# A change to a kernel

A Trainium2 kernel in raw Bass. Each change is traced through the code before it is run; then its result is given, and at the end why.

## The inputs

From the reference program:

~~~python
kernel_name = 'mk_lm_tower_d1_tok_ids512_r4_9efc51'
~~~

The reference program's inputs, by name, type and shape:

~~~text
x: int32 [32, 128]
itok_BS_0_21: int32 [32, 128]
L0_tok_W_embed: float32 [22, 128]
L0_tok_W_proj: float32 [128, 128]
L0_tok_b_proj: float32 [128]
L0_tok_W_gap: float32 [256]
L0_tok_b_gap: float32 [1]
L0_attn_Wq: float32 [8, 16]
L0_attn_Wk: float32 [8, 16]
L0_attn_Wv: float32 [8, 16, 16]
L0_attn_Wm: float32 [128, 128]
L0_ffn_Wg: float32 [128, 8]
L0_ffn_W: float32 [8, 128, 512]
L0_ffn_V: float32 [8, 128, 512]
L0_ffn_W2: float32 [8, 512, 128]
~~~

## The kernel

This version passes the check below. Parts that the changes do not touch are left out, as marked.

~~~python
import concourse.bass as bass
from concourse import mybir
from contextlib import ExitStack
def tower(nc, tok_x, tok_y, we_t, w_proj, b_proj, w_gap, b_gap, iota66, wqk_pl, wv_bd, w_m, w_g, w_up, v_up, w_down,
          eye, below, head_mask, row_consts, rank8, region0, out):
    f32 = mybir.dt.float32
    i32 = mybir.dt.int32
    ALU = mybir.AluOpType
    ACT = mybir.ActivationFunctionType
    AX = mybir.AxisListType
    NB, T, E = 32, 128, 128
    NV = we_t.shape[1]
    H = T // 2
# ... lines 14 to 21 left out
    RING = 3 * ROWS
# ... lines 23 to 29 left out
    with ctx:
# ... lines 31 to 34 left out
        def sem(name):
            return ctx.enter_context(nc.semaphore(name))
# ... lines 37 to 40 left out
        NX, F = 8, 512
        FC = F // 128
        NH, HD = 8, 16
        NQ = NB // 4
        TILES = 2 * NB * T // 128 + NX - 1
        HALF = NB // 2
        EARLY = 2 * HALF * T // 128 - NX + 1
        START, UNROLLED = NB + 1, 40
        TABLE_AT, PADS_AT = HALF + 13, 30
        ROW = E + 2
        YR = 16
        MORE = 3 * NB // 4
# ... lines 53 to 64 stand in the diff
        xd_dram = nc.dram_tensor("xd_dram", (NX * REG + 128, ROW), f32).ap()
        y_dram = nc.dram_tensor("y_dram", (2 * NB * T, E), f32).ap()
        fr, bf16 = mybir.dt.float32r, mybir.dt.bfloat16
        V3 = 3 * NV
        wet_sb = sb("wet_sb", [E, NV])
        wproj_sb = sb("wproj_sb", [E, E])
        bproj_sb = sb("bproj_sb", [E, 1])
        wgap_sb = sb("wgap_sb", [E, 2])
        bgap_sb = sb("bgap_sb", [128, 1])
        iota_sb = sb("iota_sb", [V3, 1])
# ... lines 75 to 80 left out
        h1 = thf
# ... lines 82 to 87 left out
        mask_sb = sb("mask_sb", [128, NH])
# ... lines 89 to 94 left out
        tili = sb("tili", [128, 4, TILES + 8], i32)
# ... lines 96 to 126 left out
        raw_below = al("raw_below", [128, 128])
        tokid = al("tokid", [128, NB, 2], i32)
        bgap2 = al("bgap2", [128, 1])
        zt = al("zt", [E, NV])
        gm = al("gm", [NV, NV + 2])
        gpart = al("gpart", [NV, 3, NV], bf16)
        upart = al("upart", [NV, 3, 2], bf16)
        gleft = al("gleft", [NV, 2, NV])
        uleft = al("uleft", [NV, 2, 2])
        sums4 = al("sums4", [T, 4, NB])
        thr = al("thr", [T, NB, T])
# ... lines 138 to 144 stand in the diff
        stage = [sb(f"stage{k}", [128, F]) for k in range(2)]
        x1 = [sb(f"x1{k}", [T, 4, T]) for k in range(2)]
        xn = [sb(f"xn{k}", [T, 4, T]) for k in range(2)]
        xnt = [sb(f"xnt{k}", [128, 512]) for k in range(2)]
        rden = sb("rden", [128, T])
        heads_sb = sb("heads_sb", [128, 4, T])
        ybuf = sb("ybuf", [T, YR, T])
        ont = [sb(f"ont{k}", [128, 5 * T]) for k in range(2)]
        x3t = sb("x3t", [128, 512])
        sq = [sb(f"sq{k}", [128, 1024]) for k in range(3)]
# ... lines 155 to 158 left out
        qk_k = sb("qk_k", [128, 128])
        qs = [sb(f"qs{k}", [128, 128], fr) for k in range(2)]
        kx = [sb(f"kx{k}", [128, 1024], fr) for k in range(2)]
        va = [sb(f"va{k}", [128, 4, NH, 2 * HD]) for k in range(2)]
# ... lines 163 to 174 left out
        mn = sb("mn", [128, 3, NH])
# ... lines 176 to 185 left out
        tilesf = sb("tilesf", [128, TILES])
        tilf = sb("tilf", [128, 2, TILES])
# ... lines 188 to 197 left out
        yrow = [ybuf[:, k, :] for k in range(YR)]
# ... lines 199 to 201 left out
        dest = sb("dest", [128, YR], i32)
        rowgate = sb("rowgate", [128, YR])
        of_pt = [pt[k // 2][:, 512 * (k % 2):512 * (k % 2) + 512].rearrange("p (b j) -> p b j", j=T) for k in range(4)]
        of_h = [h0q[0][:, :, :], h0q[1][:, :, :], gb[0][:, :, :], xf[:, :, :]]
        ya = [of_pt[q % 4] for q in range(NQ)]
        yb = [of_h[q % 4] for q in range(NQ)]
# ... lines 208 to 246 left out
        s_wv = sem("s_wv")
# ... lines 248 to 268 left out
        s_qk = sem("s_qk")
        s_kx = sem("s_kx")
# ... lines 271 to 273 left out
        s_p = sem("s_p")
        s_ptp = sem("s_ptp")
        s_pta = sem("s_pta")
        s_ptd = sem("s_ptd")
        s_o = sem("s_o")
# ... lines 279 to 297 left out
        s_counts = sem("s_counts")
        s_padw = sem("s_padw")
        s_xr = [sem(f"s_xr{k}") for k in range(4)]
        s_xc = sem("s_xc")
        s_xcp = sem("s_xcp")
        s_up = sem("s_up")
        s_silu = sem("s_silu")
        s_hid = sem("s_hid")
        s_dn = sem("s_dn")
        s_y = sem("s_y")
# ... lines 308 to 313 stand in the diff
        def need(eng, s, n):
            if n > 0:
                eng.wait_ge(s, n)
        def twos(a, b):
            return bass.AP(tensor=a.tensor, offset=a.offset, ap=[a.ap[0], [b.offset - a.offset, 2], [2, H]])
        def linear(r, c):
            return XP[:, r, 2 * c + 1:2 * c + 2]
        def linear_row(r):
            return twos(linear(r, 0), linear(r, 1))
        def cells(t, s, lo, hi):
# ... lines 324 to 338 left out
        def beside(a, b):
            return bass.AP(tensor=a.tensor, offset=a.offset,
# ... lines 341 to 367 left out
        def pair(piece, n, ahead):
            if 0 <= n + ahead < NB:
                piece(n + ahead)
        def quad(piece, n, ahead):
            if (n + ahead) % 4 == 0 and 0 <= n + ahead < NB:
                piece((n + ahead) // 4)
        BACK = dict(moments=(7, 11, 15, 19, 23, 28, 36, 43), roots=(8, 12, 16, 20, 24, 28, 37, 44),
                    norms=(9, 13, 17, 22, 26, 30, 39, 46), turned=(10, 14, 18, 23, 27, 31, 40, 47),
                    inputs=(11, 15, 19, 24, 28, 32, 41, 48), logits=(13, 17, 21, 25, 29, 36, 43, 50),
                    first=(14, 18, 22, 26, 33, 37, 44, 51), second=(14, 18, 22, 26, 34, 38, 45, 52),
# ... lines 378 to 384 stand in the diff
        for group, step in ((6, 50), (7, 59)):
            SENDS.update({(step + i, 0): (group, i // 2, i % 2) for i in range(8)})
        SENT_AT = [max(n for n, half in SENDS if SENDS[n, half][0] == q) + 1 for q in range(NQ)]
        def back(piece, n, at):
            if n in BACK[at]:
                piece(BACK[at].index(n))
        def pta(n):
            return n + (n + 1) // 2
        def ptd(n):
            return n // 2
        def at_tile(k):
            return slice(k, k + 1) if isinstance(k, int) else bass.ds(k, 1)
        def round_of(k, c):
            return 16 * (k // 4 + 1) if isinstance(k, int) else (k - c) * 4 + 16
        def sent_rows(k, w):
            return 16 * (k // YR + 1) if isinstance(k, int) else k - w + 16
        def over(a, n):
            return bass.AP(tensor=a.tensor, offset=a.offset, ap=[a.ap[0], a.ap[1], [0, n]])
        def each(a, n):
            return bass.AP(tensor=a.tensor, offset=a.offset, ap=[a.ap[0], [0, n], a.ap[1]])
        def store_rows(eng, c, first, end, gauge=True, linear=True, last=False):
            for h in range(2):
# ... lines 407 to 411 left out
                for d in range(2):
                    lanes = slice(64 * h + 32 * d, 64 * h + 32 * d + 32)
                    rows = M[lanes, at:at + hi - lo, 1:H + 1] if d else N[lanes, lo % RING:lo % RING + hi - lo, :]
                    if gauge:
                        eng.dma_start(lane_rows(g_dram, d, h, lo, hi), rows).then_inc(s_glst if last else s_lst[c], 16)
# ... lines 417 to 422 left out
        def copied(i, rows):
            return 4 * i + sum(a < rows for a in PARTS[i][:-1])
# ... lines 425 to 428 left out
        def _(sp):
# ... lines 430 to 432 left out
            for k in range(2):
                half = slice(NB * T // 2 * k, NB * T // 2 * (k + 1))
                sp.dma_start(tokx[:, half], tok_x[half].partition_broadcast(V3)).then_inc(s_tokx[k], 16)
# ... lines 436 to 462 left out
            def gauge_rows(first, end):
                sp.wait_ge(s_gauge, STEPS - ROWS + end)
                store_rows(sp, BLKS - 1, first, end, linear=False, last=True)
# ... lines 466 to 491 left out
            def load_gauge(q):
# ... lines 493 to 497 left out
                b = slice(4 * q, 4 * q + 4)
                sp.dma_start(h0q[q % 2][:], g_dram[0, b].rearrange("b i j -> i b j")).then_inc(s_ldq[q % 2], 16)
                sp.dma_start(gb[q % 2][:], g_dram[1, b].rearrange("b i j -> i b j")).then_inc(s_ldq[q % 2], 16)
            def load_linear(q):
# ... lines 502 to 504 left out
                b = slice(4 * q, 4 * q + 4)
                sp.dma_start(xf[:], x_dram[0, b].rearrange("b i j -> i b j")).then_inc(s_ldx, 16)
                sp.dma_start(xb[:], x_dram[1, b].rearrange("b i j -> i b j")).then_inc(s_ldx, 16)
            def load_weights(c):
                kind, e = c // NX, c % NX
                need(sp, s_sq, c - 3)
                sp.dma_start((wup, vup)[kind][:, e, :], (w_up, v_up)[kind][e]).then_inc(s_wu, 16)
# ... lines 512 to 523 left out
            def pad(e):
                sp.wait_ge(s_counts, 1)
                row = sp.value_load(tili[0:1, 2, e:e + 1], min_val=0, max_val=NX * REG)
                sp.dma_start(xd_dram[bass.ds(row, 128), :], padt[:]).then_inc(s_padw, 16)
# ... lines 528 to 531 left out
            def load(k, c):
                row = sp.value_load(tili[0:1, 0, bass.ds(k, 1)] if not isinstance(k, int) else tili[0:1, 0, k:k + 1],
# ... lines 534 to 537 left out
                sp.dma_start(xrow[c], xd_dram[bass.ds(row, 128), :]).then_inc(s_xr[c], 16)
            rows_sent(HALF // 4, 1)
            for k in range(UNROLLED):
                if k == EARLY:
                    rows_sent(MORE // 4, 2)
                load(k, k % 4)
                if 0 <= k - PADS_AT < NX:
                    pad(k - PADS_AT)
            y = y_dram.rearrange("(k b t) e -> k t b e", k=2, t=T)
            def read_back(q):
                b = slice(4 * q, 4 * q + 4)
                if q >= NQ // 2:
                    sp.wait_ge(s_fin, 2 * (q - NQ // 2) + 2)
                sp.dma_start(ya[q], y[0][:, b, :]).then_inc(s_yl[q], 16)
# ... lines 552 to 558 stand in the diff
                    sp.wait_ge(s_ys[w], 16 * len(range(w, tiles, YR)))
            for k in range(UNROLLED, TILES):
                if k == MIDDLE:
                    rows_sent(NQ, 3)
                    sp.wait_ge(s_padw, 16 * (NX + 1))
                load(k, k % 4)
                if k in (HALF_READ, MORE_READ):
                    rows_back(HALF_DONE if k == HALF_READ else MORE_DONE)
                if k in READ_AT:
                    read_back(READ_AT[k])
                if k in STORE_AT:
                    store_out(STORE_AT[k])
# ... lines 571 to 577 stand in the diff
        @block.tensor
        def _(pe):
            pe.wait_ge(s_in, 16 * 6)
            nc.tensor.matmul(ps[:, 0, 0:NV], wproj_sb[:], wet_sb[:], start=True, stop=True).then_inc(s_small, 1)
            pe.wait_ge(s_smallv, 1)
            pe.wait_ge(s_in, 16 * 6)
            nc.tensor.matmul(ps[0:NV, 1, 0:NV], zt[:], zt[:], start=True, stop=True)
            nc.tensor.matmul(ps[0:NV, 1, NV:NV + 2], zt[:], wgap_sb[:], start=True, stop=True).then_inc(s_small, 1)
            pe.wait_ge(s_smallv, 2)
            pe.wait_ge(s_oh, 1)
            for q in range(NQ):
# ... lines 589 to 601 left out
            for b in range(NB):
                of_b = slice(b * T, b * T + T)
# ... lines 604 to 620 left out
                for k in range(4):
                    m = nc.tensor.transpose(ps[:, 0, T * k:T * k + T], xn[q % 2][:, k, :], eye_sb[:])
                m.then_inc(s_xntp, 1)
            def project(q):
                r = q % 2
                pe.wait_ge(s_xnt, q + 1)
                need(pe, s_msk, q - 4)
                for k in range(4):
                    m = nc.tensor.matmul(ps[32 * k:32 * k + 32, 2, 0:T], wqk_sb[:], xnt[r][:, T * k:T * k + T],
                                         start=True, stop=True)
                m.then_inc(s_qkp, 1)
# ... lines 632 to 638 stand in the diff
                                         start=True, stop=True)
                m.then_inc(s_d, 1)
            def turn_and_attend(n):
                turned = n - 1
                q, k = turned // 4, turned % 4
                if n < NB:
                    pe.wait_ge(s_p, n + 1)
                    need(pe, s_pta, pta(n))
                    need(pe, s_ptd, ptd(n))
                if n > 0:
                    need(pe, s_pta, pta(n))
# ... lines 650 to 655 left out
                if n < NB:
                    for h in range(NH):
                        last = nc.tensor.transpose(ps[:, 5 + h // 4, T * (h % 4):T * (h % 4) + T],
                                                   sq[n % 3][:, T * h:T * h + T], eye_sb[:])
                    last.then_inc(s_ptp, 1)
                if n > 0:
                    for h in [*range(0, NH, 2), *range(1, NH, 2)]:
# ... lines 663 to 666 left out
                    for h in [*range(0, NH, 2), *range(1, NH, 2)]:
# ... lines 668 to 670 left out
                    m.then_inc(s_o, 1)
# ... lines 672 to 677 left out
            def merge(q):
                pe.wait_ge(s_on, q + 1)
                for k in range(4):
                    c = slice(T * k, T * k + T)
# ... lines 682 to 690 left out
            def gate_logits(q):
                pe.wait_ge(s_x3t, q + 1)
                pe.wait_ge(s_qk, min(q + 5, NQ))
# ... lines 694 to 699 left out
            def ranks(q):
# ... lines 701 to 703 left out
                for j in range(4):
                    of_batch = msk[:, j, :]
                    m = nc.tensor.matmul(ps[:, 2, 320 + NX * (j + 1):320 + NX * 5], ones_sb[:],
                                         bass.AP(tensor=of_batch.tensor, offset=of_batch.offset,
                                                 ap=[of_batch.ap[0], [0, 4 - j], of_batch.ap[1]]), start=False, stop=(j == 3))
                m.then_inc(s_rkp, 1)
            def column(k, c):
                pe.wait_ge(s_xr[c], round_of(k, c))
                if not (isinstance(k, int) and k < 1):
                    pe.wait_ge(s_xc, k)
                nc.tensor.transpose(ps[:, 6, 0:T], xrow[c][:, 0:E], eye_sb[:]).then_inc(s_xcp, 1)
# ... lines 715 to 721 stand in the diff
                    for n in range(FC):
                        m = nc.tensor.matmul(ps[:, 3 + half, T * n:T * n + T], w[:, T * n:T * n + T], xcol[c % 2],
                                             start=True, stop=True)
                    m.then_inc(s_up, 1)
            def down(k, c, e):
                pe.wait_ge(s_hid, k + 1)
                if k >= 1:
                    pe.wait_ge(s_y, k)
                for n in range(FC):
                    m = nc.tensor.matmul(ps[:, 7, 0:E], hid[c % 2][:, T * n:T * n + T],
                                         wdn[:, bass.ds(e, 1), n, :].rearrange("p e n -> p (e n)"),
# ... lines 733 to 769 left out
            for k in range(UNROLLED, TILES + 1):
                if k < TILES:
                    up(k, k % 4)
                if k + 1 < TILES:
# ... lines 774 to 777 left out
        def _(act):
# ... lines 779 to 781 left out
            for dst, src in ((wqk_sb[:], wqk_pl), (raw_v[:], wv_bd), (raw_m[:], w_m),
                             (wg_sb[:], w_g), (eye_sb[:], eye), (raw_below[:], below), (mask_sb[:], head_mask),
# ... lines 784 to 807 left out
            nc.scalar.activation(bass.AP(tensor=of_ones.tensor, offset=of_ones.offset,
                                         ap=[of_ones.ap[0], of_ones.ap[1], [2, H]]),
                                 bass.AP(tensor=ones.tensor, offset=ones.offset, ap=[ones.ap[0], [0, 6], [1, H]]),
# ... lines 811 to 826 left out
            def to_right_half(i, e):
                of_m, of_x = edge_rows(e)
                if of_m is not None:
                    act.wait_ge(s_row, i * ROWS + of_m)
                    m, m_to = M[0:64, slot_of(i, of_m), H:H + 1], M[64:128, slot_of(i, of_m + SKEW), 0:1]
                if of_x is not None:
                    act.wait_ge(s_lin, i * ROWS + of_x)
                    x, x_to = linear(of_x, H)[0:64], linear(of_x + SKEW, 0)[64:128]
                if of_m is not None and of_x is not None:
                    edge(beside(m_to, x_to), beside(m, x))
                elif of_m is not None:
# ... lines 838 to 874 left out
            def root_second(q):
                if BACK['roots'][q] >= START:
# ... lines 877 to 882 left out
            def values(q):
                need(act, s_o, 4 * q - 4)
# ... lines 885 to 887 left out
                nc.scalar.activation(bass.AP(tensor=v.tensor, offset=v.offset,
                                             ap=[v.ap[0], [4 * HD, 2 * NH], [3 * HD, 2], [1, HD]]),
                                     xn[q % 2][:].rearrange("p b (c j d) -> p (b c) j d", j=2, d=HD),
                                     ACT.Copy).then_inc(s_va, 1)
            def qk_high(q):
                act.wait_ge(s_qkp, q + 1)
                need(act, s_qk, q)
                nc.scalar.activation(qk_hi[:], ps[:, 2, 0:T], ACT.Copy).then_inc(s_qkh, 1)
            def square(n):
                act.wait_ge(s_d, n + 1)
                need(act, s_ptp, n - 2)
                nc.scalar.activation(sq[n % 3][:], ps[:, 3:5, :].rearrange("p a n -> p (a n)"),
                                     ACT.Square, scale=1.0 / HD ** 0.25).then_inc(s_sq, 1)
            def exponentials(n):
                act.wait_ge(s_mn, n + 1)
                for h in range(NH):
                    v = sq[n % 3][:, T * h:T * h + T]
                    m = nc.scalar.activation(v, v, ACT.Exp, bias=mn[:, n % 3, h:h + 1], scale=-1.0)
                m.then_inc(s_p, 1)
            def turned(n):
                act.wait_ge(s_ptp, n + 1)
                need(act, s_o, n - 1)
# ... lines 910 to 912 left out
            def numerators(q):
                act.wait_ge(s_o, 4 * q + 4)
# ... lines 915 to 927 left out
            def columns(k, c):
                act.wait_ge(s_xcp, k + 1)
                if not (isinstance(k, int) and k < 2):
                    act.wait_ge(s_up, 2 * k - 2)
                nc.scalar.activation(xcol[c % 2], ps[:, 6, 0:T], ACT.Copy).then_inc(s_xc, 1)
            def silu(k, c):
                act.wait_ge(s_up, 2 * k + 1)
                if not (isinstance(k, int) and k < 2):
                    act.wait_ge(s_hid, k - 1)
                nc.scalar.activation(act_up[c % 2], ps[:, 3, :], ACT.Silu).then_inc(s_silu, 1)
            def gated(k, w):
                act.wait_ge(s_dn, k + 1)
                act.wait_ge(s_dest, k + 1)
                if not (isinstance(k, int) and k < YR):
                    act.wait_ge(s_ys[w], sent_rows(k, w) - 16)
                nc.scalar.activation(yrow[w], ps[:, 7, 0:E], ACT.Copy, scale=rowgate[:, w:w + 1]).then_inc(s_y, 1)
            def gate_weights_of(k):
                if k in (0, EARLY, MIDDLE):
# ... lines 946 to 963 stand in the diff
                    tile_begins(k, k % 4)
                pair(square, n, 2)
                front(root_first, n, 'norms')
                front(qk_high, n, 'keys')
                front(tokens_high, n, 'high')
                front(posterior, n, 'exps')
                pair(exponentials, n, 1)
                pair(turned, n, 0)
                quad(numerators, n, -4)
                back(root_second, n, 'roots')
                back(inputs, n, 'inputs')
                quad(values, n, 2)
# ... lines 976 to 993 stand in the diff
            pool.wait_ge(s_pad0, 1)
            pool.memset(padt[:, E:E + 1], float(2 * NB * T)).then_inc(s_pad0, 1)
            pool.iota(tili[:, 3, 0:TILES], [[1, TILES]], base=0, channel_multiplier=0)
            pool.memset(ones_sb[:], 1.0).then_inc(s_consts, 1)
            pool.iota(tokid[:], [[T, NB], [NB * T, 2]], base=0, channel_multiplier=1).then_inc(s_consts, 1)
            pool.memset(M[:, :, 0:1], NEG)
            pool.memset(XP[:, :, 1:2], X0)
            pool.memset(XP[:, 0, 2:PAIRS], X0)
            pool.memset(spread_sb[:], 0.0)
            pool.memset(ones_f[:], 1.0).then_inc(s_init, 1)
# ... lines 1004 to 1020 left out
            def differences(s):
# ... lines 1022 to 1024 left out
                pool.tensor_tensor(C3[:, k, :, :].rearrange("p (r d) c -> p r d c", d=2),
                                   bass.AP(tensor=m.tensor, offset=m.offset, ap=[m.ap[0], [H + 1, 2], [1, 2], [1, H]]),
                                   bass.AP(tensor=n.tensor, offset=n.offset, ap=[n.ap[0], [0, 2], [0, 2], [1, H]]),
# ... lines 1028 to 1040 left out
            pool.wait_ge(s_const, 16 * 10)
            for k in range(4):
                eye = eye_sb[:, 2 * k:2 * k + 1]
                of_heads = bass.AP(tensor=eye.tensor, offset=eye.offset, ap=[eye.ap[0], [32, 4], [1, 2], [0, HD]])
                m = pool.tensor_copy(heads_sb[:, k, :].rearrange("p (c j d) -> p c j d", j=2, d=HD), of_heads)
            m.then_inc(s_consts, 1)
            def send(n, half):
                if (n, half) not in SENDS:
                    return
                q, k, j = SENDS[n, half]
                if q < NQ // 2 - 1 and half == 0:
# ... lines 1052 to 1057 stand in the diff
                    pool.wait_ge(s_y, n - START - 1)
                pool.wait_ge(s_slot, q + 1)
                pool.wait_ge(s_x3c, q + 1)
                pool.wait_ge(s_pay, q + 1)
                pool.indirect_dma_start(xd_dram, bass.IndirectOffsetOnAxis(slot[:, q, j, k:k + 1], 0),
                                        pay[q % 3][:, k, j, :], None).then_inc(s_sc[2 * k + j], 16)
            def inputs_normed(q):
                pool.wait_ge(s_hs, q + 1)
                for k in range(4):
                    m = pool.tensor_scalar(h1[:, 4 * q + k, :], h0q[q % 2][:, k, :], hs[:, q % 2, 0, k:k + 1],
                                           hs[:, q % 2, 1, k:k + 1], ALU.mult, ALU.add)
                m.then_inc(s_hx, 1)
# ... lines 1070 to 1077 stand in the diff
            def sent(q):
                if q + 2 >= NQ:
                    return
                for k in range(8):
# ... lines 1082 to 1091 stand in the diff
            for n in STEPS_OF_ATTENTION:
                front(keys_of_heads, n, 'keys')
# ... lines 1094 to 1104 stand in the diff
                scatter(k, k % YR)
        @block.vector
        def _(dve):
            chain = [0]
            def link(ins):
                chain[0] += 1
                ins.then_inc(s_dv, 1)
                dve.wait_ge(s_dv, chain[0])
            V_ = nc.vector
            dve.wait_ge(s_small, 1)
            V_.tensor_scalar(zt[:], ps[:, 0, 0:NV], bproj_sb[:, 0:1], None, ALU.add).then_inc(s_smallv, 1)
# ... lines 1116 to 1128 left out
            for k in range(2):
                half = slice(NB * T // 2 * k, NB * T // 2 * (k + 1))
                dve.wait_ge(s_tokx[k], 16)
                V_.tensor_scalar(ohx[:, half], tokx[:, half], iota_sb[:, 0:1], None, ALU.is_equal).then_inc(s_oh, 1)
# ... lines 1133 to 1137 left out
            link(V_.tensor_scalar(bgap2[:], bgap_sb[:], -2.0, None, ALU.mult))
            dve.wait_ge(s_small, 3)
            of_tokens = ps[:, 0, 0:3 * NB]
            V_.tensor_reduce(sums4[:], bass.AP(tensor=of_tokens.tensor, offset=of_tokens.offset,
                                               ap=[of_tokens.ap[0], [0, 4], [3, NB], [1, 3]]), AX.X, ALU.add).then_inc(s_sums, 1)
            dve.wait_ge(s_small, 4)
            V_.tensor_scalar(n2a[:], ps[:, 0, T:T + 1], -2.0 / T, bgap2[:, 0:1], ALU.mult, ALU.add).then_inc(s_gap, 1)
# ... lines 1145 to 1153 left out
            for i in range(BLKS):
# ... lines 1155 to 1161 left out
                def weigh(k):
# ... lines 1163 to 1167 left out
                    nc.vector.tensor_tensor(twos(u[:, 0:1], u[:, 1:2]), linear_row(k), weights_of(i * ROWS + k)[:, 0:2, ::2],
                                            ALU.mult).then_inc(s_weigh, 1)
# ... lines 1170 to 1180 left out
                def sum_of_row(k):
# ... lines 1182 to 1187 left out
                    nc.vector.tensor_tensor_scan(XP[:, k + 1, 2:PAIRS], weights_of(s)[:, 2, :], U[:, k % 2, :], linear(k + 1, 0),
                                                 ALU.mult, ALU.add).then_inc(s_lin, 1)
# ... lines 1190 to 1198 left out
                if i < BLKS - 1:
                    def from_row(t, r):
                        a = t[:, slot_of(i, ROWS) + r, :]
                        return bass.AP(tensor=a.tensor, offset=a.offset, ap=[a.ap[0], [1, H + 2]])
                    def from_linear(r):
                        a = linear(r, 0)
                        return bass.AP(tensor=a.tensor, offset=a.offset, ap=[a.ap[0], [2, H + 2]])
# ... lines 1206 to 1210 left out
                    nc.vector.tensor_scalar(te[:], ye[:], -float(X0_BITS), LN2 / ONE, ALU.add, ALU.mult).then_inc(s_ren, 1)
# ... lines 1212 to 1216 left out
            ends = slice(64, 96)
# ... lines 1218 to 1223 left out
            link(V_.tensor_scalar(tz[ends, :], yz[ends, :], -float(X0_BITS), LN2 / ONE, ALU.add, ALU.mult))
# ... lines 1225 to 1227 left out
            V_.scalar_tensor_tensor(zdiag[ends, :],
                                    bass.AP(tensor=total.tensor, offset=total.offset, ap=[total.ap[0], [0, NB]]),
                                    mz[ends, 0:1], eye_sb[ends, ends], ALU.add, ALU.mult).then_inc(s_zd, 1)
            dve.wait_ge(s_zp, 1)
            link(V_.tensor_scalar(nvt[:], ps[:, 0, 0:NB], -1.0, LNX0, ALU.mult, ALU.add))
# ... lines 1233 to 1239 left out
            def posterior(q):
                h = h0q[q % 2]
                dve.wait_ge(s_ldx, 32 * (q + 2))
                link(V_.scalar_tensor_tensor(xf[:], xf[:], 1.0 / X0, xb[:, :, ::-1], ALU.mult, ALU.mult))
                dve.wait_ge(s_half, q + 1)
                V_.tensor_tensor(h[:], xf[:], h[:], ALU.mult).then_inc(s_h0, 1)
            def moments(c, src):
# ... lines 1247 to 1253 left out
                if c == 0:
                    link(m)
                    m = V_.scalar_tensor_tensor(var[:, 0, 1, :], var[:, 0, 0, :], EPS, mv[:, 0, :, 1], ALU.mult, ALU.add)
                m.then_inc(s_var[c], 1)
            def inverse_roots(q, c, n):
                y, r, t = var[:, c, 0:n, :], r1[:, c, 0:n, :], nwt[:, 0:n, :]
                dve.wait_ge(s_root[c], q + 1)
                link(V_.scalar_tensor_tensor(t, r, -0.5, r, ALU.mult, ALU.mult))
                link(V_.tensor_tensor(t, t, y, ALU.mult))
                link(V_.scalar_tensor_tensor(r, t, 1.5, r, ALU.add, ALU.mult))
# ... lines 1264 to 1266 left out
            def first_norms(q):
# ... lines 1268 to 1271 left out
                V_.scalar_tensor_tensor(hs[:, q % 2, 1, :], mv[:, 0, :, 0], -1.0, r1[:, 0, 0, :], ALU.mult, ALU.mult).then_inc(s_hs, 1)
                need(dve, s_va, q - 1)
                need(dve, s_xntp, q - 1)
                for k in range(4):
                    m = V_.tensor_scalar(xn[q % 2][:, k, :], h[:, k, :], mv[:, 0, k, 0:1], r1[:, 0, 1, k:k + 1],
                                         ALU.subtract, ALU.mult)
                m.then_inc(s_xn, 1)
            def queries_keys(q):
                dve.wait_ge(s_qkh, q + 1)
                need(dve, s_d, 4 * q - 4)
# ... lines 1282 to 1289 stand in the diff
                V_.tensor_reduce(mn[:, n % 3, :], sq[n % 3][:].rearrange("p (h s) -> p h s", s=T), AX.X, ALU.min).then_inc(s_mn, 1)
            def turned(n):
                if n % 2:
                    dve.wait_ge(s_ptp, n + 1)
                    need(dve, s_o, n - 1)
                    V_.tensor_copy(pt[n % 2][:, 512:1024], ps[:, 6, :]).then_inc(s_ptd, 1)
            def denominators(q):
                dve.wait_ge(s_num, 2 * q + 1)
                need(dve, s_bc, q)
                V_.reciprocal(rden[:], ont[q % 2][:, 0:T]).then_inc(s_rden, 1)
            def normalise(q):
                dve.wait_ge(s_bc, q + 1)
                V_.tensor_tensor(ont[q % 2][:, T:5 * T], ont[q % 2][:, T:5 * T], ps[:, 1, :], ALU.mult).then_inc(s_on, 1)
            def residual(q):
                dve.wait_ge(s_rp, q + 1)
                dve.wait_ge(s_hx, q + 1)
                b = slice(4 * q, 4 * q + 4)
                V_.tensor_tensor(h1[:, b, :], h1[:, b, :], ps[:, 1, :].rearrange("p (b j) -> p b j", j=T),
                                 ALU.add).then_inc(s_h1, 1)
            def second_moments(q):
                dve.wait_ge(s_h1, q + 1)
                moments(1, lambda k: h1[:, 4 * q + k, :])
            def second_norms(q):
                inverse_roots(q, 1, 1)
                need(dve, s_sent, q - 2)
                for k in range(4):
                    m = V_.tensor_scalar(pay[q % 3][:, k, 0, 0:E], h1[:, 4 * q + k, :], mv[:, 1, k, 0:1], r1[:, 1, 0, k:k + 1],
                                         ALU.subtract, ALU.mult)
                m.then_inc(s_x3, 1)
            def pick(src, k):
                link(V_.tensor_reduce(top[:, k, :], src, AX.X, ALU.max))
                link(V_.tensor_tensor(eq[:], src, over(top[:, k, :], NX), ALU.is_equal))
                link(V_.tensor_tensor(eq[:], eq[:], each(rank8_sb[:], 4), ALU.mult))
                link(V_.tensor_reduce(first[:], eq[:], AX.X, ALU.max))
                link(V_.tensor_tensor(ohk[:, k], each(rank8_sb[:], 4), over(first[:], NX), ALU.is_equal))
# ... lines 1325 to 1329 left out
            def choose_second(q):
                link(V_.scalar_tensor_tensor(lg2[:], ohk[:, 0], -1e30, logits(), ALU.mult, ALU.add))
# ... lines 1332 to 1334 left out
            def read_ranks(q):
# ... lines 1336 to 1338 left out
                V_.tensor_tensor(rank[:], ps[:, 2, 320:320 + 4 * NX].rearrange("p (b e) -> p b e", e=NX), each(run[:, q, :], 4), ALU.add)
                V_.tensor_tensor(run[:, q + 1, :], ps[:, 2, 320 + 4 * NX:320 + 5 * NX], run[:, q, :], ALU.add).then_inc(s_rkc, 1)
            def places(q):
                dve.wait_ge(s_rkc, q + 1)
                both = ohk[:, :, :, :].rearrange("p j b e -> p j (b e)")
                link(V_.tensor_tensor(both, both, each(rank[:].rearrange("p b e -> p (b e)"), 2), ALU.mult))
                link(V_.tensor_reduce(slotf[:], ohk[:], AX.X, ALU.add))
                V_.tensor_copy(slot[:, q], slotf[:]).then_inc(s_slot, 1)
            def gate_weights(q):
                V_.tensor_copy(pay[q % 3][:, :, :, E:E + 1].rearrange("p b j o -> p b (j o)"), tokf[:, 4 * q:4 * q + 4, :])
                weights = [pay[q % 3][:, :, j, E + 1:ROW].rearrange("p b o -> p (b o)") for j in range(2)]
                dve.wait_ge(s_ex, q + 1)
                if q < NQ // 2:
                    link(V_.tensor_scalar(gate[:, 0, :], gate[:, 1, :], 1.0, None, ALU.add))
                    link(V_.reciprocal(weights[0], gate[:, 0, :]))
                    V_.tensor_tensor(weights[1], weights[0], gate[:, 1, :], ALU.mult).then_inc(s_pay, 1)
                else:
                    V_.tensor_scalar(weights[0], gate[:, 1, :], -0.5, 0.5, ALU.mult, ALU.add)
                    V_.tensor_scalar(weights[1], gate[:, 1, :], 0.5, 0.5, ALU.mult, ALU.add).then_inc(s_pay, 1)
            counts, tiles, ends, jump, starts = (tl[:, k, :] for k in range(5))
            def tile_experts(first, count, kinds, ends, past):
                at = slice(0, count)
                reached = past[:, 0:count * kinds].rearrange("p (t e) -> p t e", e=kinds)
                link(V_.tensor_tensor(reached, over(tilesf[:, at], kinds), each(ends, count), ALU.is_ge))
                link(V_.tensor_reduce(tilf[:, 0, at], reached[:, :, 0:kinds - 1], AX.X, ALU.add))
                for e in range(NX - 1, kinds - 1, NX):
                    others = reached[:, :, e:e + 1].rearrange("p t o -> p (t o)")
                    link(V_.scalar_tensor_tensor(tilf[:, 0, at], others, -float(NX), tilf[:, 0, at], ALU.mult, ALU.add))
                V_.tensor_copy(tili[:, 1, first:first + count], tilf[:, 0, at])
            def tile_jumps(gap, count, kinds, past):
                at = slice(0, count)
                reached = past[:, 0:count * kinds].rearrange("p (t e) -> p t e", e=kinds)
                link(V_.tensor_tensor(reached, reached, each(gap, count), ALU.mult))
                link(V_.tensor_reduce(tilf[:, 1, at], reached, AX.X, ALU.add))
            def table_constants():
                V_.memset(ones24[:], 1.0)
                link(V_.tensor_copy(tilesf[:], tili[:, 3, 0:TILES]))
            def early_counts():
# ... lines 1377 to 1381 left out
                link(V_.tensor_scalar(jump, tiles, -1.0, float(REG // 128), ALU.mult, ALU.add))
                link(V_.tensor_tensor_scan(ends, ones24[:, 0:NX], tiles, 0.0, ALU.mult, ALU.add))
            def early_tiles():
                tile_experts(0, EARLY, NX, ends, past1)
                tile_jumps(jump, EARLY, NX, past1)
                at = slice(0, EARLY)
                link(V_.tensor_tensor(tilf[:, 1, at], tilf[:, 1, at], tilesf[:, at], ALU.add))
                V_.tensor_scalar(tili[:, 0, at], tilf[:, 1, at], 128.0, None, ALU.mult).then_inc(s_table, 1)
            def early_done():
                link(V_.tensor_tensor(starts, ends, tiles, ALU.subtract))
                link(V_.tensor_scalar(starts, starts, -1.0, float(EARLY), ALU.mult, ALU.add))
# ... lines 1393 to 1398 left out
            def segments(kinds):
                to, of, gap = upto[:, 0:kinds], begin[:, 0:kinds], jump2[:, 0:kinds]
                V_.tensor_scalar(gap, to, -1.0, float(REG // 128), ALU.mult, ALU.add)
                link(V_.tensor_tensor(size2[:, 0:kinds], to, of, ALU.subtract))
                link(V_.tensor_tensor_scan(end2[:, 0:kinds], ones24[:, 0:kinds], size2[:, 0:kinds], 0.0, ALU.mult, ALU.add))
                link(V_.tensor_tensor(jump2[:, 0:kinds - 1], jump2[:, 0:kinds - 1], begin[:, 1:kinds], ALU.add))
                V_.tensor_scalar(jump2[:, NX - 1:kinds - NX:NX], jump2[:, NX - 1:kinds - NX:NX], -float(NX * REG // 128), None, ALU.add)
            def list_rows(first, end, kinds):
                tile_jumps(jump2[:, 0:kinds], end - first, kinds, past2)
                at = slice(0, end - first)
                link(V_.scalar_tensor_tensor(tilf[:, 1, at], tilf[:, 1, at], begin[:, 0:1], tilesf[:, at], ALU.add, ALU.add))
                V_.tensor_scalar(tili[:, 0, first:end], tilf[:, 1, at], 128.0, float(NX * REG),
                                 ALU.mult, ALU.min).then_inc(s_table, 1)
            def middle_counts():
                dve.wait_ge(s_rkc, MORE // 4)
                rounded(upto[:, NX:2 * NX], MORE // 4, False)
# ... lines 1415 to 1420 left out
            def middle_done():
                link(V_.tensor_tensor(end2[:, 0:2 * NX], end2[:, 0:2 * NX], size2[:, 0:2 * NX], ALU.subtract))
                link(V_.tensor_scalar(end2[:, 0:2 * NX], end2[:, 0:2 * NX], -1.0, float(MIDDLE - EARLY), ALU.mult, ALU.add))
# ... lines 1424 to 1426 left out
            def whole_tiles():
                rounded(upto[:, 0:NX], HALF // 4, True)
                rounded(upto[:, NX:2 * NX], MORE // 4, True)
# ... lines 1430 to 1439 left out
            def last_tiles():
                tile_experts(MIDDLE, TILES - MIDDLE, 3 * NX, end2[:], past2)
            def last_rows():
                list_rows(MIDDLE, TILES, 3 * NX)
            def hidden(k, c):
                dve.wait_ge(s_silu, k + 1)
                dve.wait_ge(s_up, 2 * k + 2)
                if not (isinstance(k, int) and k < 2):
                    dve.wait_ge(s_dn, k - 1)
                V_.tensor_tensor(hid[c % 2], act_up[c % 2], ps[:, 4, :], ALU.mult).then_inc(s_hid, 1)
            def destination(k, c, w):
                dve.wait_ge(s_xr[c], round_of(k, c))
                if not (isinstance(k, int) and k < YR):
                    dve.wait_ge(s_ys[w], sent_rows(k, w) - 16)
                V_.tensor_copy(rowgate[:, w:w + 1], xrow[c][:, E + 1:ROW])
                V_.tensor_copy(dest[:, w:w + 1], xrow[c][:, E:E + 1]).then_inc(s_dest, 1)
            def up_weights_of(k):
                if k in (0, EARLY, MIDDLE):
# ... lines 1458 to 1472 stand in the diff
                    dve_tile(k, k % 4, k % YR)
                if n == START + 1:
                    normalise(NQ - 1)
                pair(nearest, n, 2)
                back(read_ranks, n, 'read')
                front(queries_keys, n, 'keys')
                quad(residual, n, -7)
                back(second_moments, n, 'moments')
                front(log_posterior, n, 'logs')
                pair(turned, n, 0)
# ... lines 1483 to 1488 left out
                front(posterior, n, 'product')
                front(first_moments, n, 'moments')
                quad(denominators, n, -4)
                back(places, n, 'read')
                back(gate_weights, n, 'weights')
                for at, part in ((0, table_constants), (TABLE_AT, early_counts), (TABLE_AT, early_tiles),
                                 (NB + 9, early_done), (NB + 10, middle_counts), (NB + 12, middle_tiles),
                                 (NB + 14, middle_done), (NB + 18, whole_tiles), (NB + 24, all_counts),
                                 (NB + 25, last_counts), (NB + 26, last_tiles), (NB + 27, last_rows)):
                    if n == at:
# ... lines 1499 to 1504 stand in the diff
                V_.tensor_tensor(h1[:, b, :], h1[:, b, :], ya[q], ALU.add).then_inc(s_fin, 1)
                dve.wait_ge(s_fin, 2 * q + 1)
                V_.tensor_tensor(h1[:, b, :], h1[:, b, :], yb[q], ALU.add).then_inc(s_fin, 1)
            for k in range(UNROLLED, TILES):
# ... lines 1509 to 1516 stand in the diff
    from concourse import mybir
    from concourse.bass_utils import run_bass_kernel_spmd as run
    nc = bacc.Bacc("TRN2", target_bir_lowering=False, num_devices=1)
    x = np.asarray(inputs["x"])
    y = np.asarray(inputs["itok_BS_0_21"])
    laid = {
        "tok_x": x.reshape(-1), "tok_y": y.reshape(-1),
        "we_t": np.asarray(inputs["L0_tok_W_embed"]).T,
        "w_proj": np.asarray(inputs["L0_tok_W_proj"]),
        "b_proj": np.asarray(inputs["L0_tok_b_proj"]).reshape(-1, 1),
# ... lines 1527 to 1531 left out
    NH, HD = wq.shape
    wqk_pl = np.zeros((128, 32), wq.dtype)
    wv_bd = np.zeros((128, 128), wv.dtype)
    for h in range(NH):
        r = slice(HD * h, HD * h + HD)
        for part in range(2):
            wqk_pl[r, NH * part + h] = wq[h]
            wqk_pl[r, NH * (2 + part) + h] = wk[h]
# ... lines 1540 to 1542 left out
    part = p % 32 // NH
    q_or_k = part // 2
    laid.update({
# ... lines 1546 to 1550 left out
        "head_mask": (p[:, None] % NH == np.arange(NH)).astype(f),
# ... lines 1552 to 1564 left out
~~~

## The check

Each version is built for the chip and then run in the instruction-level simulator with its race detector on. The run must end, and the outputs must be finite and agree with the reference within bounds. A version can fail by a data race, a semaphore race, a deadlock, NaN or inf, wrong values, a read of memory that it has not written, or a refusal by the build. The simulator fills memory that was never written with NaN and refuses most reads of bytes that still belong to an earlier tile. The race detector takes semaphore waits and drains, with what follows from them, as order. Queue order serves between TensorE's matmuls and transposes, except in the row-tile case below; on another engine it does not order a compute instruction's write after an earlier compute instruction's read, whatever the distance. It also counts as data races, when nothing orders them, two engines on one PSUM bank and 32-partition quadrant, reads included; two matmuls from different row tiles of one tiling mode into one bank and quadrant; and two Pool instructions in which different Q7 cores both read or both write the same 16 partitions, the cores being counted from each operand's start partition. A wait on an engine's compute instruction covers its earlier compute instructions. Most reads of SBUF or PSUM bytes last written under another tensor's name are refused, padding included.

## Change 1, to the kernel above

~~~diff
--- before.py
+++ after.py
@@ -53,12 +53,12 @@
         MIDDLE = 2 * MORE * T // 128 - NX + 1
         HALF_DONE = MIDDLE + NX
         MORE_DONE = 2 * MORE * T // 128 + NX - 1
-        HALF_READ = HALF_DONE + 10
+        HALF_READ = HALF_DONE + 11
         MORE_READ = MORE_DONE + 12
         READ_AT = {**{HALF_READ + 2 * q: q for q in range(HALF // 4)},
                    **{MORE_READ + q - HALF // 4: q for q in range(HALF // 4, MORE // 4)}}
         ADD_AT = {k + 2: q for k, q in READ_AT.items()}
-        STORE_AT = {HALF_READ + 7 + 2 * q: q for q in range(HALF // 4 - 1)}
+        STORE_AT = {HALF_READ + 6 + 2 * q: q for q in range(HALF // 4 - 1)}
         BEHIND = 14
         SCATTERS_FROM = NB + 16
         EPS = 1e-5
@@ -138,7 +138,7 @@
         align.close()
         wspace = sb("wspace", [128, 4 * NX, F])
         wup, vup = wspace[:, 0:NX, :], wspace[:, NX:2 * NX, :]
-        wtile = [wspace[:, 2 * NX + 2 * k:2 * NX + 2 * k + 2, :] for k in range(2)]
+        wtile = [wspace[:, 2 * NX + 2 * k:2 * NX + 2 * k + 2, :] for k in range(4)]
         wdn = sb("wdn", [128, NX, FC, E])
         h0q1 = sb("h0q1", [T, 4, T])
         gb1 = sb("gb1", [T, 4, T])
@@ -308,6 +308,7 @@
         s_dest = sem("s_dest")
         s_ys = [sem(f"s_ys{k}") for k in range(YR)]
         s_yl = [sem(f"s_yl{q}") for q in range(NQ)]
+        s_yh = [sem(f"s_yh{q}") for q in range(2)]
         s_fin = sem("s_fin")
         s_sc = [sem(f"s_sc{k}") for k in range(8)]
         block = ctx.enter_context(nc.Block())
@@ -378,7 +379,7 @@
                     ranks=(15, 19, 23, 27, 35, 39, 46, 53), gates=(15, 19, 23, 27, 35, 39, 47, 54),
                     read=(16, 20, 24, 28, 36, 40, 48, 55), weights=(16, 20, 24, 28, 36, 40, 49, 56))
         SENDS = {(BACK['weights'][q] + 1 + k, j): (q, k, j) for q in range(NQ // 2 - 1) for k in range(4) for j in range(2)}
-        SENDS.update({(BACK['weights'][3] + 1 + k // 2, 2 + 2 * (k % 2) + j): (3, k, j) for k in range(4) for j in range(2)})
+        SENDS.update({(BACK['weights'][3] + 1 + i // 3, 2 + i % 3): (3, i // 2, i % 2) for i in range(8)})
         for group, step in ((4, 37), (5, 42)):
             places = ((0, 0), (0, 1), (1, 0), (2, 0), (2, 1), (3, 0), (4, 0), (4, 1))
             SENDS.update({(step + later, half): (group, i // 2, i % 2) for i, (later, half) in enumerate(places)})
@@ -552,7 +553,7 @@
                 sp.dma_start(yb[q], y[1][:, b, :]).then_inc(s_yl[q], 16)
             def store_out(q):
                 b = slice(4 * q, 4 * q + 4)
-                sp.wait_ge(s_fin, 2 * q + 2)
+                sp.wait_ge(s_fin, 2 * q + 2 if q < MORE // 4 else NQ + q + 1)
                 sp.dma_start(out[b].rearrange("b i j -> i b j"), h1[:, b, :]).then_inc(s_out, 16)
             def rows_back(tiles):
                 for w in range(YR):
@@ -571,7 +572,11 @@
             for q in range(HALF // 4 - 1, MORE // 4):
                 store_out(q)
             rows_back(TILES)
-            read_back(NQ - 2)
+            sp.wait_ge(s_fin, NQ)
+            for q in range(NQ - 2, NQ):
+                sp.dma_start(ya[q], y[0][:, 4 * q:4 * q + 4, :]).then_inc(s_yl[q], 16)
+            for q in range(NQ - 2, NQ):
+                sp.dma_start(yb[q], y[1][:, 4 * q:4 * q + 4, :]).then_inc(s_yh[q - NQ + 2], 16)
             for q in range(MORE // 4, NQ):
                 store_out(q)
             sp.wait_ge(s_out, 16 * NQ)
@@ -632,7 +637,7 @@
             def distances(n):
                 q, k = n // 4, n % 4
                 g = slice(32 * k, 32 * k + 32)
-                pe.wait_ge(s_kx, q + 1)
+                pe.wait_ge(s_kx, q + 2)
                 need(pe, s_sq, n)
                 for c in range(2):
                     m = nc.tensor.matmul(ps[:, 3 + c, :], qs[q % 2][g, :], kx[q % 2][g, 512 * c:512 * c + 512],
@@ -715,7 +720,7 @@
             def up(k, c):
                 pe.wait_ge(s_xc, k + 1)
                 for half, (free, copied_to) in enumerate(((s_silu, s_wg), (s_hid, s_wv))):
-                    w = wtile[c % 2][:, half, :]
+                    w = wtile[c][:, half, :]
                     pe.wait_ge(copied_to, k + 1)
                     if k >= 1:
                         pe.wait_ge(free, k)
@@ -946,18 +951,19 @@
                     act.wait_ge(s_wu, 16 * CHUNKS)
                     act.wait_ge(s_table, (0, EARLY, MIDDLE).index(k) + 1)
                 e = act.value_load(tili[0:1, 1, k:k + 1], min_val=0, max_val=NX - 1)
-                need(act, s_up, 2 * k - 3)
-                nc.scalar.activation(wtile[k % 2][:, 0, :], wup[:, bass.ds(e, 1), :].rearrange("p e f -> p (e f)"),
+                need(act, s_up, 2 * k - 7)
+                nc.scalar.activation(wtile[k % 4][:, 0, :], wup[:, bass.ds(e, 1), :].rearrange("p e f -> p (e f)"),
                                      ACT.Copy).then_inc(s_wg, 1)
             def tile_begins(k, c, tail=0):
                 if tail < 2:
                     silu(k, c)
                 if tail < 1:
-                    gate_weights_of(k + 1)
                     columns(k + 1, (c + 1) % 4)
             def tile_ends(k, w, head=False):
                 if not (head and k < 1):
                     gated(k - 1, (w + YR - 1) % YR)
+                if k + 2 < TILES:
+                    gate_weights_of(k + 2)
             for n in STEPS_OF_ATTENTION:
                 k = n - START
                 if 0 <= k < UNROLLED:
@@ -976,18 +982,13 @@
                 back(gates, n, 'gates')
                 if n == START - 1:
                     gate_weights_of(0)
+                    gate_weights_of(1)
                     columns(0, 0)
                 if 0 <= k < UNROLLED:
                     tile_ends(k, k % YR, head=True)
             for k in range(UNROLLED, TILES + 1):
                 tile_begins(k, k % 4, tail=max(0, k - TILES + 2))
                 tile_ends(k, k % YR)
-            for w in range(YR):
-                act.wait_ge(s_ys[w], 16 * len(range(w, TILES, YR)))
-            act.wait_ge(s_fin, NQ)
-            last = slice(4 * NQ - 4, 4 * NQ)
-            for k, back_rows in enumerate((ya[NQ - 1], yb[NQ - 1])):
-                act.dma_start(back_rows, y_dram.rearrange("(k b t) e -> k t b e", k=2, t=T)[k][:, last, :]).then_inc(s_yl[NQ - 1], 16)
         @block.gpsimd
         def _(pool):
             pool.memset(padt[:], 0.0).then_inc(s_pad0, 1)
@@ -1052,6 +1053,12 @@
                     pool.wait_ge(s_ptp, n + 1)
                 elif q < NQ // 2 - 1:
                     pool.wait_ge(s_o, n)
+                elif half == 2:
+                    pool.wait_ge(s_p, min(n + 2, NB))
+                elif half == 3:
+                    pool.wait_ge(s_ptp, n + 1)
+                elif half == 4:
+                    pool.wait_ge(s_o, n)
                 elif n > NB and half == 0:
                     pool.wait_ge(s_silu, n - START + 1)
                 elif n > NB:
@@ -1070,8 +1077,9 @@
             def keys_of_heads(q):
                 pool.wait_ge(s_qk, q + 1)
                 need(pool, s_d, 4 * q - 4)
-                pool.tensor_tensor(kx[q % 2][:].rearrange("p (h s) -> p h s", s=T), each(qk_k[:], NH),
-                                   over(mask_sb[:], T), ALU.mult).then_inc(s_kx, 1)
+                heads = slice(0, NH // 2 if q == 0 else NH)
+                pool.tensor_tensor(kx[q % 2][:].rearrange("p (h s) -> p h s", s=T)[:, heads, :], each(qk_k[:], heads.stop),
+                                   over(mask_sb[:, heads], T), ALU.mult).then_inc(s_kx, 1)
             def copy_inputs(q):
                 pool.wait_ge(s_x3, q + 1)
                 pool.tensor_copy(pay[q % 3][:, :, 1, 0:E], pay[q % 3][:, :, 0, 0:E]).then_inc(s_x3c, 1)
@@ -1082,10 +1090,13 @@
                     pool.wait_ge(s_sc[k], 16 * q + 16)
                 pool.engine_nop().then_inc(s_sent, 1)
             def rows_before_scatter(k):
-                return k + 14 if k < 18 else max(k + 1, 32 + 2 * (k - 18) // 3)
+                return k + 15 if k < 18 else max(k + 1, 33 + 2 * (k - 18) // 3)
             def scatter(k, w):
                 pool.wait_ge(s_dest, k + 1)
-                pool.wait_ge(s_y, rows_before_scatter(k))
+                rows = rows_before_scatter(k)
+                pool.wait_ge(s_y, rows)
+                if k > 0 and rows_before_scatter(k - 1) == rows:
+                    pool.wait_ge(s_silu, min(rows + 2, TILES))
                 pool.nop(nofuse=True)
                 pool.indirect_dma_start(y_dram, bass.IndirectOffsetOnAxis(dest[:, w:w + 1], 0), yrow[w], None,
                                         bounds_check=2 * NB * T - 1, oob_is_err=False).then_inc(s_ys[w], 16)
@@ -1094,11 +1105,12 @@
                 for q in range(NQ):
                     if n == SENT_AT[q]:
                         sent(q)
+                for place in range(2, 5):
+                    send(n, place)
                 back(copy_inputs, n, 'turned')
                 front(inputs_normed, n, 'norms')
                 send(n, 0)
-                for place in range(1, 6):
-                    send(n, place)
+                send(n, 1)
                 if n >= SCATTERS_FROM:
                     scatter(n - SCATTERS_FROM, (n - SCATTERS_FROM) % YR)
             for k in range(START + UNROLLED - SCATTERS_FROM, TILES):
@@ -1282,8 +1294,13 @@
                 link(V_.scalar_tensor_tensor(qk_x[:], qk_hi[:].bitcast(f32), rowc_sb[:, 0:1], ps[:, 2, 0:T],
                                              ALU.mult, ALU.add))
                 V_.tensor_scalar(qs[q % 2][:], qk_x[:], rowc_sb[:, 1:2], rowc_sb[:, 2:3], ALU.mult, ALU.add)
-                need(dve, s_kx, q)
+                need(dve, s_kx, q and q + 1)
                 V_.tensor_scalar(qk_k[:], qk_x[:], rowc_sb[:, 3:4], rowc_sb[:, 4:5], ALU.mult, ALU.add).then_inc(s_qk, 1)
+                if q == 0:
+                    dve.wait_ge(s_qk, 1)
+                    heads = slice(NH // 2, NH)
+                    V_.tensor_tensor(kx[0][:].rearrange("p (h s) -> p h s", s=T)[:, heads, :], each(qk_k[:], NH // 2),
+                                     over(mask_sb[:, heads], T), ALU.mult).then_inc(s_kx, 1)
             def nearest(n):
                 dve.wait_ge(s_sq, n + 1)
                 need(dve, s_p, n - 2)
@@ -1458,15 +1475,15 @@
                     dve.wait_ge(s_wu, 16 * CHUNKS)
                     dve.wait_ge(s_table, (0, EARLY, MIDDLE).index(k) + 1)
                 e = dve.value_load(tili[0:1, 1, k:k + 1], min_val=0, max_val=NX - 1)
-                need(dve, s_up, 2 * k - 2)
-                V_.tensor_copy(wtile[k % 2][:, 1, :], vup[:, bass.ds(e, 1), :].rearrange("p e f -> p (e f)")).then_inc(s_wv, 1)
+                need(dve, s_up, 2 * k - 6)
+                V_.tensor_copy(wtile[k % 4][:, 1, :], vup[:, bass.ds(e, 1), :].rearrange("p e f -> p (e f)")).then_inc(s_wv, 1)
             def dve_tile(k, c, w, tail=0):
-                if tail < 1:
-                    up_weights_of(k + 1)
                 if tail < 2:
                     hidden(k, c)
                 if tail < 2:
                     destination(k, c, w)
+                if k + 2 < TILES:
+                    up_weights_of(k + 2)
             for n in STEPS_OF_ATTENTION:
                 k = n - START
                 if 0 <= k < UNROLLED:
@@ -1499,6 +1516,7 @@
                         part()
                 if n == START - 1:
                     up_weights_of(0)
+                    up_weights_of(1)
             def add_rows(q):
                 b = slice(4 * q, 4 * q + 4)
                 dve.wait_ge(s_yl[q], 32)
@@ -1509,8 +1527,13 @@
                 dve_tile(k, k % 4, k % YR, tail=max(0, k - TILES + 2))
                 if k in ADD_AT:
                     add_rows(ADD_AT[k])
-            for q in range(MORE // 4, NQ):
-                add_rows(q)
+            for half, landed in ((ya, s_yl[NQ - 2:NQ]), (yb, s_yh)):
+                for q in range(MORE // 4, NQ):
+                    b = slice(4 * q, 4 * q + 4)
+                    dve.wait_ge(landed[q - MORE // 4], 16)
+                    if half is yb:
+                        dve.wait_ge(s_fin, 2 * NQ - 4 + q - MORE // 4 + 1)
+                    V_.tensor_tensor(h1[:, b, :], h1[:, b, :], half[q], ALU.add).then_inc(s_fin, 1)
 def kernel(**inputs):
     import numpy as np
     import concourse.bacc as bacc
~~~

### Trace

1. Hunks in order.
 - Constants: HALF_READ 59 to 60, STORE_AT offset 7 to 6.
 - `wtile` has four pairs.
 - New `s_yh`.
 - Group 3 of SENDS is repacked.
 - `store_out` threshold for q >= 6.
 - SP reads back q = 6, 7, the latter in place of ACT.
 - `distances` waits `s_kx` q+2.
 - `up` reads `wtile[c]`.
 - ACT and DVE fill weights two tiles ahead.
 - The ACT tail DMAs are gone.
 - Pool: waits in `send`, `keys_of_heads` halves q = 0, scatter thresholds, send order.
 - DVE: writes the other half of `kx[0]`, weight order, final adds.

2. Numbers. TILES = 64+7 = 71, EARLY = 25, MIDDLE = 41, START = 33, HALF_DONE = 49, MORE_DONE = 55, HALF_READ = 60, MORE_READ = 67. READ_AT = 60, 62, 64, 66 for q 0..3 and 67, 68 for q 4, 5. ADD_AT = 62, 64, 66, 68, 69, 70. STORE_AT = 66, 68, 70 for q 0..2. All are below 71, so no entry is lost.

3. Can SP stall on a store whose add needs a later load? At 66, store 0 needs `s_fin` 2, from DVE tile 62. At 68, store 1 needs 4, from tile 64. At 70, store 2 needs 6, from tile 66. Each load up to that k was issued first in the body. Read 4 at 67 needs 2 and read 5 at 68 needs 4, both earlier adds.

4. `wtile`: k = 3 gives rows 22..23 of 32, in bounds. Writers use k % 4 and `up(k, k % 4)` reads the same index. Reuse: tile k overwrites tile k-4. The first half of `up(k-4)` brings `s_up` to 2(k-4)+1 = 2k-7, the ACT wait; the second half brings 2k-6, the DVE wait. Whether rows 20..23 of `wspace` have another user stands in lines left out.

5. Are all weights filled once and in order? Step 32 fills 0 and 1, then tile k fills k+2; k = 68 fills 70, and the guard `k + 2 < TILES` stops. Table waits: weights 25 are taken at tile 23, n = 56, needing `s_table` 2, scheduled at NB+12 = 44. Weights 41 are taken at tile 39, n = 72, needing 3, from `last_rows` at n = 59. Weights 1 follow weights 0, whose waits on `s_wu` and `s_table` stand. ACT's fill k+2 needs up(k-2), which does not depend on it.

6. Split keys, q = 0. DVE increments `s_qk`, waits for 1, then writes heads 4..7 of `kx[0]`; Pool writes heads 0..3. The bytes are disjoint. PE waits for 2, so it needs both increments. Could Pool's q = 1 increment stand in for one? It needs `s_qk` 2, which DVE gives only after `need(dve, s_kx, q and q + 1)` = 2. The total is 9 and q = 7 waits for 9. This wait also protects `qk_k` from the rewrite at q = 1. Pool's q = 2 write to `kx[0]` waits `s_d` 4, behind PE's wait for both halves.

7. Operands: `each(qk_k[:], 4)` is [P,4,128], `over(mask_sb[:, 4:8], 128)` matches, and the output is four heads of 128. Both inputs and the output are full-partition SBUF tensors, so the differing-quadrant hang on VectorE does not arise. Is `mask_sb` loaded for DVE? It is in ACT's constant list; DVE reads constants of that family (`rowc_sb`) in the same function, but its wait on them is left out.

8. Sends of group 3: weights[3] = 28, so n = 29 and 30 take places 2, 3, 4 and n = 31 takes 2, 3: eight sends. The loop covers places 2..4. The waits are `s_p` 31, 32, 32; `s_ptp` 30, 31, 32; `s_o` 29, 30. ACT reaches `s_p` n+2 in step n through `exponentials(n + 1)`; PE reaches `s_ptp` n+1 and `s_o` n in step n. Does any of them need Pool's later pieces of that step? At n = 31 the only back piece is `copy_inputs(5)`, into pay[2], which attention does not read. The front lead of `inputs_normed` is left out, but the front pieces of q = 7 must precede its distances near n = 26.

9. SENT_AT[3] becomes 32. `sent(2)` is at n = 29, ahead of the sends, so each `s_sc` is drained before its next use. `second_norms(5)` at n = 30 needs three `sent`, which are done by 29. Group 4 begins at 37, behind `sent(3)`.

10. Scatter thresholds. rows(0) = 15, rows(17) = 32, rows(18) = rows(19) = 33, rows(48) = 53, rows(54) = 57, rows(63) = 64, rows(70) = 71. `gated(k)` waits for scatter k-16, so rows(k) <= k+16 is required: k+15 holds. With equality at k = 19, Pool also waits `s_silu` 35, that is silu(34). This needs hidden(33) and weights 34 (from tile 32), hence destinations only up to 32, whose scatter is 16. No cycle: destination(35) is the first user of scatter 19. Later R - 17 < k holds with more room. `min(..., TILES)` caps the count at 71.

11. SP at 60 waits for scatter 48, needing `s_y` 53, with loads to 60 issued. At 67 it waits for scatter 54, needing 57. Pool's last send at n = 66 comes after scatter(17), which needs `s_y` 32, so SP's wait before load 41 can be met.

12. The end. Lost with the ACT block are all `s_ys` waits and `s_fin` NQ; SP has `rows_back(TILES)` and `sp.wait_ge(s_fin, NQ)`. Buffers of q = 6, 7 are those of q = 2, 3; value 8 means their adds are done. DVE: 12 increments up to tile 70, then ya adds give 13, 14; yb(6) waits 13, yb(7) waits 14, giving 15, 16. Stores wait NQ+q+1 = 15, 16. Each landing has its own semaphore, at 16. Stores are 3 + 3 + 2 = 8, matching `16 * NQ`.

13. SP's `store_out(5)` before `rows_back(TILES)` needs `s_fin` 12, from tile 70, without the final reads. This closes without a cycle.

14. Weighing: no printed line shows a fault. The riskiest new access is DVE's write into `kx[0]` beside Pool's, closed by PE's wait `q + 2` and DVE's wait `q and q + 1`. Residual risk is the unseen `wspace` users and DVE's constants wait. The forecast is that the version passes.

Verdict before the run: it passes the check (chance of passing: 82 in 100).

### Result

The version passed the check.

## Why change 1 passed

A near version deadlocked:

~~~text
DeadlockException: Deadlock detected!
simulate(): machine quiescent with 5 timeline(s) still parked — deadlock:
  Core 0: SP is stuck at I-16945 (UnconditionalBranch, just after kernel.py:557): s_out (Sem141) is 112 and must be >= 128. Everything found on this core that adds to it has run; SP I-1630 (DMACopy, kernel.py:557) is the last in program order.
  Core 0: DVE is stuck at I-16955 (EventSemaphore, just after kernel.py:1536): barrier_Pool_Activation_PE_DVE_SP_release (Sem97) is 0 and must be >= 1. PL I-16960 (EventSemaphore) would add 4, but comes 1 instruction after I-16959, where PL is stuck.
[cut]
~~~

From that version to this one:

~~~diff
--- before.py
+++ after.py
@@ -59,5 +59,5 @@
                    **{MORE_READ + q - HALF // 4: q for q in range(HALF // 4, MORE // 4)}}
         ADD_AT = {k + 2: q for k, q in READ_AT.items()}
-        STORE_AT = {HALF_READ + 7 + 2 * q: q for q in range(HALF // 4 - 1)}
+        STORE_AT = {HALF_READ + 6 + 2 * q: q for q in range(HALF // 4 - 1)}
         BEHIND = 14
         SCATTERS_FROM = NB + 16
~~~

The easiest place to break was the store schedule. Moving `HALF_READ` to `HALF_DONE + 11` makes it 60, while the SP loop `range(UNROLLED, TILES)` ends at k = 70. `STORE_AT` is only consulted through `if k in STORE_AT`, so a key past the loop is dropped silently. With `HALF_READ + 6 + 2 * q` the keys are 66, 68 and 70, and all three are met. The trailing loops add stores 3 to 5 and 6 to 7, which makes eight. The final wait `16 * NQ` = 128 is therefore reachable.

The near version kept the offset 7. Its keys are 67, 69 and 71, so `store_out(2)` is never issued. Seven stores give 7 × 16 = 112, exactly the message's "s_out (Sem141) is 112 and must be >= 128", with everything that adds to it already run. DVE is parked at the closing barrier because SP never arrives. The missing block of `out` would also stay unwritten.

The rule comes from the code: the number of DMAs issued must match the final count. The message confirms it. The earlier stores do not wait on absent work either: store 2 at k = 70 needs `s_fin` 6, which the add at DVE tile 66 gives.

The trace in hindsight. The forecast was right. Step 2 decided it by showing every key below 71, and step 12 by counting 3 + 3 + 2 stores against `16 * NQ`. One side claim is false. Step 10 says of silu(34) "This needs hidden(33)"; its printed wait is `s_hid` >= k - 1 = 33, which hidden(32), the 33rd increment, meets. The absence of a cycle still holds.

Steps 4, 7 and 8 rested partly on left-out lines: other users of `wspace`, DVE's wait for its constants, and the lead of the front pieces. The pass settles these doubts for the simulator only; a run on the chip is not run.

To carry over. When a change shifts a step constant that feeds a table looked up inside a bounded loop, recompute every key against the loop's last index. Then count the DMAs issued against the final semaphore wait.
